# Flamingo gated cross-attention block followed by a top-two mixture-of-experts layer

A Trainium2 kernel in raw Bass, and a series of changes to it. Each change is traced through the code, then its result is given.

The kernel normalises 8 batches of 256 tokens, runs cross-attention over context and tokens for 16 units (two per batch), adds the gated result to `xs`, and routes each token to two of eight experts through `slots_dram`. Each engine has its own program; in the main phase PE, ACT, DVE and Pool walk a software pipeline of ticks with `SL = 16` slots, where `due` and `batch_due` decide which stage of which unit or batch an engine issues. Slots fix the order within one engine only, and semaphores order the engines against each other. Bank 7 of `PS` is shared in turn by `OT`, `MISC`, `LOGITS` and `POS`, so every PE write there must follow the DVE and ACT reads of the previous use. SP, ACT and Pool issue the DMAs that fill the stacked operands `kst` and `qst`, and Pool issues those that clear the slots and scatter the routed rows.

## The inputs

The reference program's inputs, by name, type and shape:

~~~text
x: float32 [8, 256, 128]
ctx_1024: float32 [8, 64, 128]
g_xattn: float32 [1]
g_ffn: float32 [1]
L0_xattn_Wq: float32 [128, 128]
L0_xattn_Wkv: float32 [128, 256]
L0_xattn_Wout: float32 [128, 128]
L0_xattn_bout: float32 [128]
L0_ffn_Wg: float32 [128, 8]
L0_ffn_bg: float32 [8]
L0_ffn_W1: float32 [8, 128, 512]
L0_ffn_W2: float32 [8, 128, 512]
L0_ffn_W3: float32 [8, 512, 128]
~~~

## The kernel

This version passes the check below. Parts that the changes do not touch are left out, as marked.

~~~python
import concourse.bass as bass
from concourse import mybir
from contextlib import ExitStack
def flamingo_gated_block(nc, x, ctx, g_xattn, g_ffn, wq, wk, wv, wout, bout, wg, bg, w1, w2, w3,
                         slots_dram, answers_dram, out):
    fp32, bf16 = mybir.dt.float32, mybir.dt.bfloat16
    i32, u32 = mybir.dt.int32, mybir.dt.uint32
    ALU = mybir.AluOpType
    ACT = mybir.ActivationFunctionType
    AX = mybir.AxisListType
    B, N, D = x.shape
    M = ctx.shape[1]
    HEADS, HD = 16, 8
    PAIRS = HEADS // 2
    UP = 4
    UNITS = 2 * B
    KEYS = M + N
    T = B * N
    TILES = T // 128
    GROUPS = ((0, 1), (1, 1), (2, 2), (4, 2), (6, 2))
    GROUP_OF = [g for g, (_, n) in enumerate(GROUPS) for _ in range(n)]
    STORES = B // 2
    E, _, H = w1.shape
    HC = H // 128
    TOPK = 2
    CAP = int(T / E * 1.25)
    SLOTS = E * CAP
    ST_TILES = (CAP + 127) // 128
    LAST = CAP - 128 * (ST_TILES - 1)
    SCALE = float(HD) ** -0.5
    QROW = 6 * HD
    KROWS = 64
    QPART = (0, 0, 0, 1, 1, 2)
    KPART = (0, 1, 2, 0, 1, 0)
    VB = 18
    VBLKS = 3 * PAIRS * 2
    VW = 32
    ROW = D + 2
    NEVER = 1 << 22
    MASKED = -1e30
    CLEAR = 5
    EPS = 1e-5
    es = ExitStack()
    with es:
        def sb(name, shape, dt=fp32):
            return es.enter_context(nc.sbuf_tensor(name, shape, dt))
        def sem(name):
            return es.enter_context(nc.semaphore(name))
        PS = es.enter_context(nc.psum_tensor("PS", [128, 8, 512], fp32))
# ... lines 50 to 119 left out
        def keys_of(r, g):
            b0, n = GROUPS[g]
            return kst[r, b0 * PAIRS * KEYS:(b0 + n) * PAIRS * KEYS].rearrange("p (g b k) -> p g b k", g=PAIRS, b=n)
        def queries_of(r, g):
            b0, n = GROUPS[g]
            return qst[r, b0 * PAIRS * N:(b0 + n) * PAIRS * N].rearrange("p (g b n) -> p g b n", g=PAIRS, b=n)
        kf = kst[:, :].bitcast(fp32)
        o = 0
        def room(n):
            nonlocal o
            o += n
            return kf[:, o - n:o]
# ... lines 132 to 140 left out
        def vblock(b, chunk, pair, par):
            v0 = ((b * 3 + chunk) * 2 * PAIRS + 2 * pair + par) * VB
            return vp[:, v0:v0 + VW]
        def vplaces(p0, p1, b, chunk, n):
            v = vp[p0:p1, (b * 3 + chunk) * 2 * PAIRS * VB:(b * 3 + chunk + n) * 2 * PAIRS * VB]
            return bass.AP(tensor=v.tensor, offset=v.offset,
                           ap=[v.ap[0], [2 * VB, n * PAIRS], [VB + HD + 1, 2], [1, HD]])
        def vones(p0, p1, b, chunk, par, n):
            v = vp[p0:p1, (b * 3 + chunk) * 2 * PAIRS * VB + par * VB + 9 * par + HD:
                   (b * 3 + chunk) * 2 * PAIRS * VB + par * VB + 9 * par + HD + 1]
            return bass.AP(tensor=v.tensor, offset=v.offset,
                           ap=[v.ap[0], [3 * 2 * PAIRS * VB, B - b], [2 * VB, n * PAIRS]])
        w_in = sem("w_in")
        x_in = [sem(f"x_in{g}") for g in range(len(GROUPS))]
        ctx_in = sem("ctx_in")
        small_in = sem("small_in")
        zeros_set = sem("zeros_set")
        vp_zeroed = sem("vp_zeroed")
        vp_set = sem("vp_set")
        fixed_in = [sem(f"fixed_in{i}") for i in range(2)]
        consts = sem("consts")
        cast = sem("cast")
        bias_scaled = sem("bias_scaled")
        bias_added = sem("bias_added")
        dram_zero = sem("dram_zero")
        stat = sem("stat")
# ... lines 167 to 212 left out
        lab_ready = sem("lab_ready")
        d01_ready = sem("d01_ready")
        e01_done = sem("e01_done")
        pos_ready = sem("pos_ready")
        wts_done = sem("wts_done")
        dest_ready = sem("dest_ready")
        sent = [sem(f"sent{i}") for i in range(2)]
        wx_in = [sem(f"wx_in{i}") for i in range(2)]
        w3_in = [sem(f"w3_in{i}") for i in range(2)]
        ex_in = [sem(f"ex_in{e}") for e in range(E)]
        xT_ready = sem("xT_ready")
        xT_done = sem("xT_done")
        h_ready = sem("h_ready")
# ... lines 226 to 228 left out
        yr_done = sem("yr_done")
        added = sem("added")
        stored = sem("stored")
        S_ROUTE = 7
        S_WTS = 5
        S_STAT = 2 * TILES
        N_CONSTS = 17
        EVERY, BATCHES = range(UNITS), range(B)
        SL = 16
        AT_S1 = -2 * SL
        AT_MAX = -2 * SL + 2
        AT_SPLIT = -SL
        AT_MT = -SL + 3
        AT_MROW = -SL + 4
        AT_S2 = 0
        AT_EXP = 1
        AT_SEL = (9, 17)
        AT_PV = tuple(SL + 5 + 2 * i for i in range(5))
        AT_OTS = SL + 15
        AT_OT = 2 * SL + 1
        AT_INV = 2 * SL + 3
        AT_NORM = 2 * SL + 4
        AT_ATTT = 2 * SL + 6
        AT_ATTC = 2 * SL + 8
        AT_PROJ = 2 * SL + 10
        AT_X1 = 2 * SL + 12
        AT_STAT = (2 * SL + 13, 2 * SL + 15)
        AT_RSTD = 2 * SL + 15
        AT_TOK = 3 * SL + 2
        AT_H2T = 3 * SL + 6
        AT_H2C = 3 * SL + 8
        AT_LG = 3 * SL + 10
        AT_TOP = (3 * SL + 12, 3 * SL + 13, 3 * SL + 15, 4 * SL, 4 * SL + 1, 4 * SL + 3, 4 * SL + 5, 4 * SL + 6)
        AT_E01 = 4 * SL + 4
        AT_POS = 4 * SL + 13
        AT_DEST = (4 * SL + 8, 4 * SL + 15, 5 * SL, 5 * SL + 1, 5 * SL + 2)
        AT_SENT = (5 * SL + 4, 5 * SL + 6, 5 * SL + 12, 5 * SL + 20)
        def due(tick, slot, at):
            n = SL * tick + slot - at
            return n // SL if n % SL == 0 else None
        def batch_due(tick, slot, at):
            U = due(tick, slot, at)
            return U // 2 if U in EVERY and U % 2 else None
        O = PS[:, 6, 0:N]
        MT = PS[0:4 * UP, 6, N:2 * N]
        OT = PS[:, 7, 0:N].rearrange("p (t j c) -> p t j c", t=2, j=UP)
        MISC = PS[:, 7, N:2 * N]
        LOGITS = PS[:, 7, 0:2 * E].rearrange("p (t e) -> p t e", e=E)
        POS = PS[:, 7, 2 * E:4 * E].rearrange("p (t e) -> p t e", e=E)
        PT_COLS = ((64, 320, 0), (320, 512, 64), (0, 64, 192))
        def place(U):
            b = U // 2
            return GROUP_OF[b], b - GROUPS[GROUP_OF[b]][0], UP * (U % 2)
        block = es.enter_context(nc.Block())
        def load_q(eng, g, par, r, landed):
            row = 64 * par + HD * r
            b0, n = GROUPS[g]
            eng.wait_ge((q1_done, q2_done, q3_done)[QPART[r]], b0 + n)
            eng.dma_start(queries_of(slice(row, row + HD), g).rearrange("p g b n -> p g (b n)"),
                          qp[64 * par:64 * par + 64, QPART[r], b0:b0 + n, :].rearrange("p b n -> p (b n)")
                          ).then_inc(landed, 16)
        def load_k(eng, g, par, r, landed):
            row = 64 * par + HD * r
            b0, n = GROUPS[g]
            eng.wait_ge((k1_done, k2_done, k3_done)[KPART[r]], b0 + n)
            eng.dma_start(keys_of(slice(row, row + HD), g).rearrange("p g b k -> p g (b k)"),
                          kp[64 * par:64 * par + 64, KPART[r], b0:b0 + n, :].rearrange("p b k -> p (b k)")
                          ).then_inc(landed, 16)
        def load_part(eng, load, parts_, g, part, landed):
            for r in range(6):
                if parts_[r] == part:
                    load(eng, g, 0, r, landed)
                    load(eng, g, 1, r, landed)
        def load_quarter(eng, g, quarter):
            load, parts_ = ((load_q, QPART), (load_k, KPART))[quarter // 2]
            for part in ((0,), (1, 2))[quarter % 2]:
                load_part(eng, load, parts_, g, part, stack_in[g])
        def stacked(eng, g):
            eng.wait_ge(stack_in[g], 16 * (24 if g else 16))
            if g == 0:
                eng.wait_ge(stack_pool, 16 * 8)
        @block.sync
        def _(sp):
            def load_tokens(g):
                b0, n = GROUPS[g]
                sp.dma_start(xs[:, 2 * b0:2 * (b0 + n), :], x_tiles(x)[:, 2 * b0:2 * (b0 + n), :]).then_inc(x_in[g], 16)
# ... lines 315 to 319 left out
            load_tokens(4)
            for s, w in ((gx, g_xattn.partition_broadcast(128)), (gf, g_ffn.partition_broadcast(128)), (wgs, wg),
                         (bg2[:, 0, :], bg.partition_broadcast(128)), (bg2[:, 1, :], bg.partition_broadcast(128)),
                         (wos, wout), (bb, bout.partition_broadcast(128))):
                sp.dma_start(s[:, :], w).then_inc(small_in, 16)
            sp.wait_ge(consts, 5)
            sp.wait_ge(zeros_set, 1)
            for g0, g1 in ((0, 1), (1, len(GROUPS))):
                b0, b1 = GROUPS[g0][0], sum(GROUPS[g1 - 1])
                for par in range(2):
                    rows_ = slice(64 * par + QROW, 64 * par + KROWS)
                    fv = fill[:, :]
                    sp.dma_start(kst[rows_, b0 * PAIRS * KEYS:b1 * PAIRS * KEYS].rearrange("p (a k) -> p a k", k=4 * KEYS),
                                 bass.AP(tensor=fv.tensor, offset=fv.offset,
                                         ap=[fv.ap[0], [0, (b1 - b0) * PAIRS // 4], [1, 4 * KEYS]])
                                 ).then_inc(fixed_in[g0], 16)
                    zv = zeros[0:KROWS - QROW, :]
                    sp.dma_start(qst[rows_, b0 * PAIRS * N:b1 * PAIRS * N].bitcast(fp32)
                                 .rearrange("p (a k) -> p a k", k=256),
                                 bass.AP(tensor=zv.tensor, offset=zv.offset,
                                         ap=[zv.ap[0], [0, (b1 - b0) * PAIRS * N // 512], [1, 256]])
                                 ).then_inc(fixed_in[g0], 16)
                if g0 == 0:
                    load_part(sp, load_q, QPART, 0, 0, stack_in[0])
                    load_part(sp, load_k, KPART, 0, 0, stack_in[0])
                    load_part(sp, load_q, QPART, 0, 2, stack_in[0])
                    load_part(sp, load_k, KPART, 0, 2, stack_in[0])
                    load_quarter(sp, 1, 0)
                    load_quarter(sp, 1, 2)
            def load_maxima(U):
                gp, i, g0 = place(U)
                sp.wait_ge(mrow_done, U + 1)
                for par in range(2):
                    row = 64 * par + QROW
                    sp.dma_start(queries_of(slice(row, row + 2), gp)[:, g0:g0 + UP, i, :],
                                 mrow[2 * UP * par:2 * UP * par + 2 * UP, U % 2, :]).then_inc(m_in[U % 2], 16)
            def load_expert(e):
                if e >= 2:
                    sp.wait_ge(h_ready, HC * (e - 1))
                sp.dma_start(w1s[:, e % 2, :], w1[e]).then_inc(wx_in[e % 2], 16)
                sp.dma_start(w2s[:, e % 2, :], w2[e]).then_inc(wx_in[e % 2], 16)
                if e >= 2:
                    sp.wait_ge(yo_ready, e - 1)
                sp.dma_start(w3s[:, e % 2, :, :], w3[e].rearrange("(c p) d -> p c d", p=128)
                             ).then_inc(w3_in[e % 2], 16)
            def store_tokens(g):
                sp.wait_ge(x1_done, 2 * g + 2)
                sp.dma_start(x_tiles(out)[:, 4 * g:4 * g + 4, :], xs[:, 4 * g:4 * g + 4, :]).then_inc(stored, 16)
            load_quarter(sp, 2, 0)
# ... lines 369 to 383 left out
            for i in range(2):
                sp.wait_ge(sent[i], 16 * 4 * B // 2)
            sp.wait_ge(st_ready, UP * UNITS)
            for e in range(E):
                r0 = e * CAP
# ... lines 389 to 398 left out
        def _(pool):
            nc.gpsimd.memset(ident[:, :], 0.0).then_inc(consts, 1)
            pool.wait_ge(consts, 1)
            nc.gpsimd.affine_select(out=ident[:, :], in_=ident[:, :], compare_op=ALU.not_equal, fill=1.0, base=0,
                                    pattern=[[-1, 128]], channel_multiplier=1).then_inc(consts, 1)
            nc.gpsimd.memset(half[:, :], -0.5).then_inc(consts, 1)
            nc.gpsimd.memset(fill[:, :], 0.0).then_inc(consts, 1)
            pool.wait_ge(consts, 4)
            nc.gpsimd.memset(fill[0:2, :], -1.0).then_inc(consts, 1)
            def rstd_of(g):
                b0, n = GROUPS[g]
                t0, t1 = 2 * b0, 2 * (b0 + n)
                pool.wait_ge(stat, 2 * t1)
                nc.gpsimd.tensor_scalar(veps[:, t0:t1], mv[:, t0:t1, 1], 1.0, EPS, ALU.mult, ALU.add
                                        ).then_inc(eps_added, 1)
                pool.wait_ge(eps_added, g + 1)
                nc.gpsimd.tensor_tensor(rstd[:, t0:t1], veps[:, t0:t1], half[:, 0:t1 - t0], ALU.pow
                                        ).then_inc(rstd_ready, 1)
            def third_parts(b):
                pool.wait_ge(q2_done, b + 1)
                nc.gpsimd.tensor_tensor(qp[:, 2, b, :], rq[b % 3], qp[:, 1, b, :], ALU.subtract).then_inc(q3_done, 1)
                pool.wait_ge(k2_done, b + 1)
                nc.gpsimd.tensor_tensor(kp[:, 2, b, :], rk[b % 3], kp[:, 1, b, :], ALU.subtract).then_inc(k3_done, 1)
            rstd_of(0)
            nc.gpsimd.memset(maskb[:, :], 0.0).then_inc(consts, 1)
            nc.gpsimd.memset(ones[:, :], 1.0).then_inc(consts, 1)
            nc.gpsimd.memset(halves[:, :, :], 0.0).then_inc(consts, 1)
            nc.gpsimd.memset(blank[:, :, :], 0.0).then_inc(consts, 1)
            rstd_of(1)
            pool.wait_ge(consts, 9)
            for i, p0 in enumerate((0, 64)):
                if i:
                    pool.wait_ge(consts, 11)
                mv_, hv = maskb[p0:p0 + 64, :], halves[p0:p0 + 64, :, :]
                nc.gpsimd.affine_select(out=mv_, in_=mv_, compare_op=ALU.is_ge, fill=MASKED, base=0,
                                        pattern=[[-1, 128]], channel_multiplier=1).then_inc(consts, 1)
                nc.gpsimd.affine_select(out=hv, in_=hv, compare_op=ALU.not_equal, fill=1.0, base=0,
                                        pattern=[[64, 2], [-1, 128]], channel_multiplier=1).then_inc(consts, 1)
            pool.wait_ge(consts, 13)
            pool.wait_ge(vp_zeroed, 2)
            for par in range(2):
                nc.gpsimd.memset(vones(0, 128, 0, 0, par, 2), 1.0).then_inc(vp_set, 1)
            pool.wait_ge(vp_set, 2)
            for par in range(2):
                nc.gpsimd.memset(vones(64, 128, 0, 2, par, 1), 1.0).then_inc(vp_set, 1)
            pool.wait_ge(vp_set, 4)
            rstd_of(2)
            load_part(pool, load_q, QPART, 0, 1, stack_pool)
# ... lines 447 to 452 left out
            nc.gpsimd.affine_select(out=tri[:, :], in_=ones[:, :], compare_op=ALU.is_ge, fill=0.0, base=0,
                                    pattern=[[1, 128]], channel_multiplier=-1).then_inc(consts, 1)
            nc.gpsimd.iota(iotak[:, :, :], pattern=[[0, 4], [1, E]], base=0, channel_multiplier=0,
                           allow_small_or_imprecise_dtypes=True).then_inc(consts, 1)
            nc.gpsimd.iota(rows[:, :, :, :, D:D + 1].rearrange("p b k t c -> p (b k t) c").bitcast(i32),
                           pattern=[[2 * 128, B], [0, TOPK], [128, 2], [0, 1]], base=0,
                           channel_multiplier=1).then_inc(consts, 1)
            nc.gpsimd.iota(blank[:, :, D:D + 1].bitcast(i32), pattern=[[0, CLEAR], [0, 1]], base=NEVER,
                           channel_multiplier=0).then_inc(consts, 1)
            pool.wait_ge(small_in, 16 * 7)
            pool.wait_ge(tanh_done, 1)
            nc.gpsimd.tensor_scalar(bb[:, :], bb[:, :], tgx[:, 0:1], None, ALU.mult).then_inc(bias_scaled, 1)
            def add_bias(b):
                if b == 0:
                    pool.wait_ge(bias_scaled, 1)
                    pool.wait_ge(xn_ready, B)
                bv = bb[:, :]
                xv = xs[:, 2 * b:2 * b + 2, :]
                nc.gpsimd.tensor_tensor(xv, xv, bass.AP(tensor=bv.tensor, offset=bv.offset,
                                                        ap=[bv.ap[0], [0, 2], [1, D]]), ALU.add
                                        ).then_inc(bias_added, 1)
            def clear_slots(n):
                if n == 0:
                    pool.wait_ge(consts, N_CONSTS)
                nc.gpsimd.dma_start(slots_dram.rearrange("(p n) c -> p n c", p=128)[:, CLEAR * n:CLEAR * n + CLEAR, :],
                                    blank[:, :, :]).then_inc(dram_zero, 16)
            def select(U, i):
                pool.wait_ge(exp_done, 2 * UP * U + UP * (i + 1))
                v = pt[:, U % 2, UP * i:UP * i + UP, :]
                last = v[:, :, 0:128].rearrange("p h (c q) -> p h c q", c=2)
                nc.gpsimd.affine_select(out=last, in_=last, compare_op=ALU.is_ge, fill=0.0, base=64,
                                        pattern=[[0, UP], [0, 2], [1, 64]], channel_multiplier=-1).then_inc(sel_done, 1)
                mid = v[:, :, 320:448]
                nc.gpsimd.affine_select(out=mid, in_=mid, compare_op=ALU.is_ge, fill=0.0, base=0,
                                        pattern=[[0, UP], [1, 128]], channel_multiplier=-1).then_inc(sel_done, 1)
            def norm_batch(b):
                pool.wait_ge(stat, S_STAT + 4 * (b + 1))
                nc.gpsimd.tensor_scalar(veps2[:, b % 2, :], mv2[:, b % 2, :, 1], 1.0, EPS, ALU.mult, ALU.add
                                        ).then_inc(eps_added, 1)
                pool.wait_ge(eps_added, len(GROUPS) + b + 1)
                nc.gpsimd.tensor_tensor(rstd2[:, b % 2, :], veps2[:, b % 2, :], half[:, 0:2], ALU.pow
                                        ).then_inc(rstd_ready, 1)
            def send_rows(b, n):
                k, t = n // 2, n % 2
                if n == 0:
                    if b == 0:
                        pool.wait_ge(dram_zero, 16 * (SLOTS // 128 // CLEAR))
                    pool.wait_ge(dest_ready, b + 1)
                    pool.wait_ge(row1_done, b + 1)
                nc.gpsimd.indirect_dma_start(
                    out=slots_dram, out_offset=bass.IndirectOffsetOnAxis(
                        ap=dest[:, b % 2, 2 * t + k:2 * t + k + 1], axis=0),
                    in_=rows[:, b, k, t, :], in_offset=None,
                    bounds_check=SLOTS - 1, oob_is_err=False).then_inc(sent[b % 2], 16)
            for tick in range(-1, UNITS + 7):
                for slot in range(SL):
                    if slot == 4 and tick + 1 in BATCHES:
                        add_bias(tick + 1)
                    if slot == 5 and 0 <= tick < SLOTS // 128 // CLEAR:
                        clear_slots(tick)
                    for i in range(2):
# ... lines 514 to 521 left out
            for e in range(E):
                if e == 0:
                    pool.wait_ge(stored, 16 * STORES)
                else:
                    pool.wait_ge(added, 16 * ST_TILES * e)
                for s in range(ST_TILES):
                    pool.wait_ge(yr_done, ST_TILES * e + s + 1)
                    n = 128 if s < ST_TILES - 1 else LAST
                    nc.gpsimd.indirect_dma_start(
# ... lines 531 to 535 left out
        def _(act):
# ... lines 537 to 539 left out
            act.dma_start(xs[:, 4:8, :], x_tiles(x)[:, 4:8, :]).then_inc(x_in[2], 16)
            act.wait_ge(zeros_set, 1)
            v0 = B // 2 * VBLKS * VB
            nz = (B * VBLKS * VB + VW - v0) // 16
# ... lines 544 to 549 left out
            def tokens_turned(b):
                act.wait_ge(tr_ready, b + 1)
                nc.scalar.copy(hcat[:, b, M:KEYS], PS[:, b % 2, 0:N]).then_inc(hT_ready, 1)
# ... lines 553 to 578 left out
            def maxima_row(U):
                act.wait_ge(mT_ready, U + 1)
                if U >= 2:
                    act.wait_ge(m_in[U % 2], 32 * (U // 2))
                nc.scalar.copy(mrow[:, U % 2, :], MT).then_inc(mrow_done, 1)
            def exponentials(U, h):
                n = 2 * UP * U + h
                if h == 0 and U >= 2:
                    act.wait_ge(pv_done, U - 1)
                act.wait_ge(st_ready, n // 2 + 1)
                nc.scalar.activation(pt[:, U % 2, h, :], PS[:, 4 + h % 2, :], ACT.Exp, scale=SCALE
                                     ).then_inc(exp_done, 1)
            def values_out(V):
                act.wait_ge(pv_done, V + 1)
                if V == 0:
                    act.wait_ge(q3_done, B)
                    act.wait_ge(k3_done, B)
                if V >= 2:
                    act.wait_ge(oT_ready, V - 1)
                nc.scalar.copy(ots[:, V % 2, :], O).then_inc(ot_done, 1)
            def attention_out(b):
                act.wait_ge(attT_ready, b + 1)
                if b >= 1:
                    act.wait_ge(y_ready, b)
                nc.scalar.copy(attT, MISC).then_inc(attT_done, 1)
            def tokens_turned_again(b):
                act.wait_ge(h2T_ready, b + 1)
                nc.scalar.copy(h2t, MISC).then_inc(h2T_done, 1)
                nc.scalar.copy(rows[:, b, 1, :, 0:D], rows[:, b, 0, :, 0:D]).then_inc(row1_done, 1)
            for tick in range(-1, UNITS + 7):
                for slot in range(SL):
                    for h in range(2 * UP):
                        if (U := due(tick, slot, AT_EXP + 4 * (h // 2) + h % 2)) in EVERY:
                            exponentials(U, h)
                    if (U := due(tick, slot, AT_MROW)) in EVERY:
                        maxima_row(U)
# ... lines 615 to 625 left out
            def tokens_in(e):
                act.wait_ge(xT_ready, e + 1)
                if e >= 2:
                    act.wait_ge(h_ready, HC * (e - 1))
                nc.scalar.copy(xT[:, e % 2, :], PS[:, e % 2, 0:CAP]).then_inc(xT_done, 1)
# ... lines 631 to 641 left out
        def _(dve):
            nc.vector.memset(zeros[:, :], 0.0).then_inc(zeros_set, 1)
            nc.vector.memset(vp[:, 0:B // 2 * VBLKS * VB], 0.0).then_inc(vp_zeroed, 1)
            def stats_of(g):
# ... lines 646 to 655 left out
            def norm_tokens(b):
                dve.wait_ge(rstd_ready, GROUP_OF[b] + 1)
                if b >= 2:
                    dve.wait_ge(tr_ready, b - 1)
                for i in range(2):
                    t = 2 * b + i
                    c = nc.vector.tensor_scalar(xn[b % 2][:, i, :], xs[:, t, :], mv[:, t, 0:1], rstd[:, t:t + 1],
                                                ALU.subtract, ALU.mult)
                c.then_inc(xn_ready, 1)
# ... lines 665 to 683 left out
            for b in range(B):
# ... lines 685 to 687 left out
                if b < 2:
                    stats_of(3 + b)
            def maxima(U, p):
                n = UP * U + p
                dve.wait_ge(s_ready, n + 1)
                a = 2 * (n % 2)
                nc.vector.tensor_reduce(mx[:, U % 2, 0, 2 * p:2 * p + 2], PS[:, a:a + 2, 0:192], axis=AX.X, op=ALU.max)
                nc.vector.tensor_reduce(mx[:, U % 2, 1, 2 * p:2 * p + 2], PS[:, a:a + 2, 192:512], axis=AX.X,
                                        op=ALU.max).then_inc(max_done, 1)
            def split_maxima(U, step):
                m = mx[:, U % 2, :, :].rearrange("p t (g q) -> p t q g", q=2)
                if step == 0:
                    dve.wait_ge(max_done, UP * (U + 1))
                    if U >= 2:
                        dve.wait_ge(mT_ready, U - 1)
                    nc.vector.tensor_copy(mxb[:, U % 2, :, :, 0, :], m).then_inc(split_done, 1)
                if step == 1:
                    dve.wait_ge(split_done, 2 * U + 1)
                    nc.vector.tensor_tensor(mxb[:, U % 2, :, :, 1, :], m, mxb[:, U % 2, :, :, 0, :], ALU.subtract
                                            ).then_inc(split_done, 1)
            def invert(V):
                dve.wait_ge(oT_ready, V + 1)
                nc.vector.reciprocal(rec[:, :, :, :], OT[:, :, :, HD:2 * HD + 2:HD + 1]).then_inc(rec_done, 1)
# ... lines 711 to 723 left out
            def tokens_norm(b, step):
                base = S_STAT + 4 * b
                if step == 0:
# ... lines 727 to 731 left out
                    nc.vector.scalar_tensor_tensor(v, MISC.rearrange("p (t d) -> p t d", t=2), tgx[:, 0:1], v,
                                                   ALU.mult, ALU.add).then_inc(x1_done, 1)
                if step == 1:
                    dve.wait_ge(x1_done, b + 1)
                    for i in range(2):
                        nc.vector.bn_stats(stats[:, i, :], xs[:, 2 * b + i, :]).then_inc(stat, 1)
# ... lines 738 to 741 left out
            def tokens_out(b):
                dve.wait_ge(rstd_ready, len(GROUPS) + b + 1)
                for i in range(2):
                    c = nc.vector.tensor_scalar(rows[:, b, 0, i, 0:D], xs[:, 2 * b + i, :], mv2[:, b % 2, i, 0:1],
                                                rstd2[:, b % 2, i:i + 1], ALU.subtract, ALU.mult)
                c.then_inc(h2_ready, 1)
            def top_two(b, step):
                r = S_ROUTE * b
                if step == 0:
                    dve.wait_ge(lg_ready, b + 1)
                    nc.vector.tensor_tensor(lg[:, :, :], LOGITS, bg2[:, :, :], ALU.add).then_inc(route, 1)
                if step == 1:
                    dve.wait_ge(route, r + 1)
                    for t in range(2):
                        c = nc.vector.max(top[:, t, :], lg[:, t, :])
                    c.then_inc(route, 1)
                if step == 2:
                    dve.wait_ge(route, r + 2)
                    for t in range(2):
                        c = nc.vector.max_index(topi[:, t, :], top[:, t, :], lg[:, t, :])
                    c.then_inc(route, 1)
                    nc.vector.tensor_tensor(d01[:, :], top[:, :, 1], top[:, :, 0], ALU.subtract).then_inc(d01_ready, 1)
                if step == 3:
                    dve.wait_ge(route, r + 3)
                    nc.vector.tensor_copy(idxf[:, :].rearrange("p (t k) -> p t k", t=2), topi[:, :, 0:TOPK]
                                          ).then_inc(route, 1)
                if step == 4:
                    dve.wait_ge(route, r + 4)
                    iv = idxf[:, :]
                    nc.vector.tensor_tensor(oh[:, :, :], iotak[:, :, :],
                                            bass.AP(tensor=iv.tensor, offset=iv.offset, ap=[iv.ap[0], [1, 4], [0, E]]),
                                            ALU.is_equal).then_inc(route, 1)
                if step == 5:
                    dve.wait_ge(route, r + 5)
                    ov = oh[:, :, :].rearrange("p (t k) e -> p t k e", k=TOPK)
                    if b >= 2:
                        dve.wait_ge(pos_ready, b - 1)
                    nc.vector.tensor_tensor(lab[:, b % 2, :, :], ov[:, :, 0, :], ov[:, :, 1, :], ALU.add
                                            ).then_inc(lab_ready, 1)
                if step == 6:
                    dve.wait_ge(lab_ready, b + 1)
                    nc.vector.tensor_tensor(run1[:, :], run[:, b % 2, :], lab[:, b % 2, 0, :], ALU.add
                                            ).then_inc(route, 1)
                if step == 7:
                    dve.wait_ge(route, r + 6)
                    if b >= 1:
                        dve.wait_ge(pos_ready, b)
                    nc.vector.tensor_tensor(run[:, (b + 1) % 2, :], run1[:, :], lab[:, b % 2, 1, :], ALU.add
                                            ).then_inc(route, 1)
            def destinations(b, step):
                wr = S_WTS * b
                if step == 0:
                    dve.wait_ge(e01_done, b + 1)
                    nc.vector.tensor_scalar(s01[:, :], e01[:, :], 1.0, None, ALU.add).then_inc(wts_done, 1)
                if step == 1:
                    dve.wait_ge(wts_done, wr + 1)
                    nc.vector.reciprocal(rows[:, b, 0, :, D + 1], s01[:, :]).then_inc(wts_done, 1)
                    dve.wait_ge(pos_ready, b + 1)
                    pv = POS
                    nc.vector.tensor_tensor(ohp[:, :, :].rearrange("p (t k) e -> p t k e", k=TOPK),
                                            bass.AP(tensor=pv.tensor, offset=pv.offset,
                                                    ap=[pv.ap[0], [E, 2], [0, TOPK], [1, E]]),
                                            oh[:, :, :].rearrange("p (t k) e -> p t k e", k=TOPK),
                                            ALU.mult).then_inc(wts_done, 1)
                if step == 2:
                    dve.wait_ge(wts_done, wr + 3)
                    nc.vector.tensor_tensor(rows[:, b, 1, :, D + 1], rows[:, b, 0, :, D + 1], e01[:, :], ALU.mult)
                    nc.vector.tensor_reduce(posk[:, :], ohp[:, :, :], axis=AX.X, op=ALU.add).then_inc(wts_done, 1)
                if step == 3:
                    dve.wait_ge(wts_done, wr + 4)
                    nc.vector.tensor_scalar(over[:, :], posk[:, :], float(CAP), float(NEVER), ALU.is_gt, ALU.mult)
                    nc.vector.scalar_tensor_tensor(slotf[:, :], idxf[:, :], float(CAP), posk[:, :], ALU.mult, ALU.add
                                                   ).then_inc(wts_done, 1)
                if step == 4:
                    dve.wait_ge(wts_done, wr + 5)
                    if b >= 2:
                        dve.wait_ge(sent[b % 2], 16 * 4 * (b // 2))
                    nc.vector.scalar_tensor_tensor(dest[:, b % 2, :], slotf[:, :], -1.0, over[:, :], ALU.add, ALU.add
                                                   ).then_inc(dest_ready, 1)
            dve.wait_ge(consts, N_CONSTS)
            for tick in range(-2, UNITS + 7):
                for slot in range(SL):
                    for step in range(2):
                        if (U := due(tick, slot, AT_SPLIT + step)) in EVERY:
                            split_maxima(U, step)
                    for p in range(UP):
                        if (U := due(tick, slot, AT_MAX + 4 * p)) in EVERY:
                            maxima(U, p)
                    if (U := due(tick, slot, AT_INV)) in EVERY:
                        invert(U)
                    if (U := due(tick, slot, AT_NORM)) in EVERY:
                        normalize(U)
                    if (b := batch_due(tick, slot, AT_X1)) in BATCHES:
                        tokens_norm(b, 0)
                    for step in range(2):
                        if (b := batch_due(tick, slot, AT_STAT[step])) in BATCHES:
                            tokens_norm(b, step + 1)
                    if (b := batch_due(tick, slot, AT_TOK)) in BATCHES:
                        tokens_out(b)
                    for step in range(8):
                        if (b := batch_due(tick, slot, AT_TOP[step])) in BATCHES:
                            top_two(b, step)
                    for step in range(5):
                        if (b := batch_due(tick, slot, AT_DEST[step])) in BATCHES:
                            destinations(b, step)
            def gated(e, c):
                n = HC * e + c
                dve.wait_ge(gate_done, n + 1)
                nc.vector.tensor_tensor(hid[:, e % 2, c, :], PS[:, 4 + n % 2, 0:CAP], gate[:, n % 2, :],
                                        ALU.mult).then_inc(hid_done, 1)
# ... lines 852 to 867 left out
        def _(pe):
            def transpose(src, n, bank):
                for i in range(n):
                    c = nc.tensor.transpose(PS[:, bank, 128 * i:128 * i + 128], src[:, i, :], ident[:, :])
                return c
            def turn_tokens_in(b):
                pe.wait_ge(xn_ready, b + 1)
                if b >= 2:
                    pe.wait_ge(hT_ready, b - 1)
                transpose(xn[b % 2], 2, b % 2).then_inc(tr_ready, 1)
            pe.wait_ge(consts, 2)
            pe.wait_ge(ctx_in, 16)
            transpose(ctxs, 4, 7).then_inc(ctxT_ready, 1)
# ... lines 881 to 902 left out
            def scores(U, p):
                gp, i, g0 = place(U)
                n = UP * U + p
                if p == 0 and U % 2 == 0 and i == 0:
                    stacked(pe, gp)
                    if gp < 2:
                        pe.wait_ge(fixed_in[gp], 16 * 4)
                if n >= 2:
                    pe.wait_ge(max_done, n - 1)
                a = 2 * (n % 2)
                heads = []
                for par in range(2):
                    heads.append((PS[:, a + par, :], slice(64 * par, 64 * par + KROWS), slice(64 * par, 64 * par + 64)))
# ... lines 916 to 950 left out
            def values(V, step):
                b, g0 = V // 2, UP * (V % 2)
                if step == 0:
                    pe.wait_ge(sel_done, 4 * (V + 1))
                    if V >= 1:
                        pe.wait_ge(ot_done, V)
                    pe.wait_ge(mrow_done, min(V + 3, UNITS))
                chunk = step // 2
                c0, c1, q0 = PT_COLS[chunk]
# ... lines 960 to 979 left out
            def turn_values(V):
                pe.wait_ge(ot_done, V + 1)
                if V >= 1:
                    pe.wait_ge(att_done, V)
                if V % 2 == 0 and V >= 2:
                    pe.wait_ge(x1_done, V // 2)
                if V % 2 == 0 and V >= 4:
                    pe.wait_ge(wts_done, S_WTS * (V // 2 - 2) + 3)
                if V % 2 and V >= 3:
                    pe.wait_ge(route, S_ROUTE * ((V - 3) // 2) + 1)
                for t in range(2):
                    c = nc.tensor.transpose(PS[:, 7, 128 * t:128 * t + 128], ots[:, V % 2, 128 * t:128 * t + 128],
                                            ident[:, :])
                c.then_inc(oT_ready, 1)
            def turn_attention(b):
                pe.wait_ge(att_done, 2 * b + 2)
                for t in range(2):
                    c = nc.tensor.transpose(MISC[:, 128 * t:128 * t + 128], att[:, b % 2, t, :], ident[:, :])
                c.then_inc(attT_ready, 1)
            def project(b):
                pe.wait_ge(attT_done, b + 1)
                if b == 0:
                    pe.wait_ge(small_in, 16 * 7)
                for t in range(2):
                    c = nc.tensor.matmul(MISC[:, 128 * t:128 * t + 128], attT[:, 128 * t:128 * t + 128], wos[:, :],
                                         start=True, stop=True)
                c.then_inc(y_ready, 1)
            def turn_tokens(b):
                pe.wait_ge(h2_ready, b + 1)
                pe.wait_ge(att_done, min(2 * b + 3, UNITS))
                if b >= 1:
                    pe.wait_ge(wts_done, S_WTS * (b - 1) + 3)
                for t in range(2):
                    c = nc.tensor.transpose(MISC[:, 128 * t:128 * t + 128], rows[:, b, 0, t, 0:D], ident[:, :])
                c.then_inc(h2T_ready, 1)
            def logits(b):
                pe.wait_ge(h2T_done, b + 1)
                for t in range(2):
                    c = nc.tensor.matmul(LOGITS[:, t, :], h2t[:, 128 * t:128 * t + 128], wgs[:, :],
                                         start=True, stop=True)
                c.then_inc(lg_ready, 1)
            def positions(b):
                pe.wait_ge(lab_ready, b + 1)
                pe.wait_ge(route, S_ROUTE * b)
                pe.wait_ge(x1_done, min(b + 2, B))
                cur, rn = lab[:, b % 2, :, :], run[:, b % 2, :]
                nc.tensor.matmul(POS[:, 0, :], tri[:, :], cur[:, 0, :], start=True, stop=False)
                nc.tensor.matmul(POS[:, 0, :], ones[:, :], rn, start=False, stop=True)
                nc.tensor.matmul(POS[:, 1, :], tri[:, :], cur[:, 1, :], start=True, stop=False)
                nc.tensor.matmul(POS[:, 1, :], ones[:, :], cur[:, 0, :], start=False, stop=False)
                nc.tensor.matmul(POS[:, 1, :], ones[:, :], rn, start=False, stop=True).then_inc(pos_ready, 1)
            pe.wait_ge(consts, N_CONSTS)
            pe.wait_ge(cast, 1)
            pe.wait_ge(rq_done, B)
            pe.wait_ge(rk_done, B)
            for tick in range(-2, UNITS + 7):
                for slot in range(SL):
                    for p in range(UP):
                        if (U := due(tick, slot, AT_S2 + 4 * p)) in EVERY:
                            scores_t(U, p)
                        if (U := due(tick, slot, AT_S1 + 4 * p)) in EVERY:
                            scores(U, p)
# ... lines 1042 to 1058 left out
            def turn(e):
                pe.wait_ge(ex_in[e], 32)
                if e >= 2:
                    pe.wait_ge(xT_done, e - 1)
                for s in range(ST_TILES):
                    n = 128 if s < ST_TILES - 1 else LAST
                    c = nc.tensor.transpose(PS[:, e % 2, 128 * s:128 * s + n], ex[0:n, e, s, 0:D], ident[0:n, 0:n])
                c.then_inc(xT_ready, 1)
# ... lines 1067 to 1100 left out
def x_tiles(ap):
    return ap.rearrange("b (t p) d -> p (b t) d", p=128)
def kernel(x, ctx_1024, g_xattn, g_ffn, L0_xattn_Wq, L0_xattn_Wkv, L0_xattn_Wout, L0_xattn_bout,
# ... lines 1104 to 1108 left out
    def by_parity(w):
        return _np.asarray(w).reshape(128, 8, 2, 8).transpose(0, 2, 3, 1).reshape(128, 128)
# ... lines 1111 to 1116 left out
    for name, a in ins.items():
        a = _np.ascontiguousarray(a)
        arrays[f"in_{name}"] = a
        args[name] = nc.dram_tensor(f"in_{name}", a.shape, _mybir.dt.from_np(a.dtype), kind="ExternalInput").ap()
    fp32 = _mybir.dt.float32
    args["slots_dram"] = nc.dram_tensor("slots", (8 * 320, 130), fp32, kind="Internal").ap()
    args["answers_dram"] = nc.dram_tensor("answers", (2 * 2048, 128), fp32, kind="Internal").ap()
    args["out"] = nc.dram_tensor("out_0", (8, 256, 128), fp32, kind="ExternalOutput").ap()
# ... lines 1125 to 1128 left out
~~~

## The check

Each version is built for the chip and then run in the instruction-level simulator with its race detector on. The run must end, and the outputs must be finite and agree with the reference within bounds. A version can fail by a data race (a PSUM bank conflict among them), a semaphore race, a deadlock, NaN or inf, wrong values, a read of memory that it has not written, or a refusal by the build. The simulator fills memory that was never written with NaN and refuses most reads of bytes that still belong to an earlier tile.

## Change 1, to the kernel above

~~~diff
--- before.py
+++ after.py
@@ -1021,7 +1021,6 @@
             def positions(b):
                 pe.wait_ge(lab_ready, b + 1)
                 pe.wait_ge(route, S_ROUTE * b)
-                pe.wait_ge(x1_done, min(b + 2, B))
                 cur, rn = lab[:, b % 2, :, :], run[:, b % 2, :]
                 nc.tensor.matmul(POS[:, 0, :], tri[:, :], cur[:, 0, :], start=True, stop=False)
                 nc.tensor.matmul(POS[:, 0, :], ones[:, :], rn, start=False, stop=True)
@@ -1032,7 +1031,7 @@
             pe.wait_ge(cast, 1)
             pe.wait_ge(rq_done, B)
             pe.wait_ge(rk_done, B)
-            for tick in range(-2, UNITS + 7):
+            for tick in range(-2, UNITS + 5):
                 for slot in range(SL):
                     for p in range(UP):
                         if (U := due(tick, slot, AT_S2 + 4 * p)) in EVERY:
~~~

The change removes the `x1_done` wait from `positions` and ends the PE engine's main loop two ticks earlier, at `UNITS + 5`. Two things are to be checked: whether `tokens_norm` has finished reading `MISC` for batch `b + 1` before `positions(b)` writes `POS` in the same bank of `PS`, and whether every PE stage of the last batch falls due inside the shortened loop.

`MISC` is `PS[:, 7, N:2 * N]`, and `POS` covers columns 16 to 31 of the same bank, both on all 128 partitions. A batch stage falls at its constant plus `SL * (2b + 1)`. For batch 1, `project` writes `MISC` in tick 5, slot 10, and DVE reads it in `tokens_norm(1, 0)` in slot 12. PE issues `positions(0)` for slot 13 of that tick.

Its remaining waits are `lab_ready` at 1, given by `top_two(0, 5)` in slot 3, and `route` at 0, which holds from the start. The `max_done` wait of `scores` in slot 12 asks only for the maxima of slot 6. None of these asks for more than DVE work queued ahead of the `MISC` read, so PE can write `POS` while that read is unfinished.

The last PE stage is `AT_POS = 4 * SL + 13`. Batch 7 reaches it in tick 19, and `range(-2, UNITS + 5)` runs through tick 20, so no stage is lost. The unordered read and write share bank 7 and its quadrants, where the hardware does not arbitrate.

Verdict: it fails with a data race.

Result: the version failed with a data race.

~~~text
PsumBankConflict: PSUM bank conflict (core 0): PE WRITE(PS) and the earlier DVE READ(PS) both use PSUM bank 7, partitions 0-31, and nothing orders them: the earlier instruction is DVE instruction #176 and engine PE is only synchronized with DVE instructions through #171. Two engines may not access one 2048-byte PSUM bank within the same 32-partition quadrant at the same time, reads included and whether or not their bytes overlap (here partitions 0-127 on DVE and 0-127 on PE): the bank is one single-ported RAM per partition and the hardware does not arbitrate. On trn2 the NEFF runs to completion and NRT reports TRAINIUM_NC_ERROR_TYPE_PSUM_COLLISION (NRT_EXEC_COMPLETED_WITH_ERR, code 1004), a colliding read can return corrupted data and a colliding Activation or DVE write is mostly dropped; measured for every pairing of a PE write, an Activation read or write and a DVE read or write in one block, clean across quadrants and across banks. Order the two with a semaphore wait, or put them on different banks. (neuron-cc's scheduler fences such pairs, in a pass concourse does not run; Tile serializes the accesses to each PSUM bank.)
[cut]
~~~

## Change 2, to the kernel above

~~~diff
--- before.py
+++ after.py
@@ -237,7 +237,7 @@
         SL = 16
         AT_S1 = -2 * SL
         AT_MAX = -2 * SL + 2
-        AT_SPLIT = -SL
+        AT_SPLIT = -SL + 1
         AT_MT = -SL + 3
         AT_MROW = -SL + 4
         AT_S2 = 0
@@ -255,14 +255,14 @@
         AT_STAT = (2 * SL + 13, 2 * SL + 15)
         AT_RSTD = 2 * SL + 15
         AT_TOK = 3 * SL + 2
-        AT_H2T = 3 * SL + 6
-        AT_H2C = 3 * SL + 8
-        AT_LG = 3 * SL + 10
-        AT_TOP = (3 * SL + 12, 3 * SL + 13, 3 * SL + 15, 4 * SL, 4 * SL + 1, 4 * SL + 3, 4 * SL + 5, 4 * SL + 6)
-        AT_E01 = 4 * SL + 4
-        AT_POS = 4 * SL + 13
-        AT_DEST = (4 * SL + 8, 4 * SL + 15, 5 * SL, 5 * SL + 1, 5 * SL + 2)
-        AT_SENT = (5 * SL + 4, 5 * SL + 6, 5 * SL + 12, 5 * SL + 20)
+        AT_H2T = 3 * SL + 4
+        AT_H2C = 3 * SL + 6
+        AT_LG = 3 * SL + 8
+        AT_TOP = 3 * SL + 9
+        AT_E01 = 3 * SL + 12
+        AT_POS = 3 * SL + 13
+        AT_DEST = 3 * SL + 14
+        AT_SENT = (4 * SL + 4, 4 * SL + 6, 4 * SL + 12, 4 * SL + 20)
         def due(tick, slot, at):
             n = SL * tick + slot - at
             return n // SL if n % SL == 0 else None
@@ -504,7 +504,7 @@
                         ap=dest[:, b % 2, 2 * t + k:2 * t + k + 1], axis=0),
                     in_=rows[:, b, k, t, :], in_offset=None,
                     bounds_check=SLOTS - 1, oob_is_err=False).then_inc(sent[b % 2], 16)
-            for tick in range(-1, UNITS + 7):
+            for tick in range(-1, UNITS + 5):
                 for slot in range(SL):
                     if slot == 4 and tick + 1 in BATCHES:
                         add_bias(tick + 1)
@@ -605,7 +605,7 @@
                 act.wait_ge(h2T_ready, b + 1)
                 nc.scalar.copy(h2t, MISC).then_inc(h2T_done, 1)
                 nc.scalar.copy(rows[:, b, 1, :, 0:D], rows[:, b, 0, :, 0:D]).then_inc(row1_done, 1)
-            for tick in range(-1, UNITS + 7):
+            for tick in range(-1, UNITS + 5):
                 for slot in range(SL):
                     for h in range(2 * UP):
                         if (U := due(tick, slot, AT_EXP + 4 * (h // 2) + h % 2)) in EVERY:
@@ -819,14 +819,14 @@
                     nc.vector.scalar_tensor_tensor(dest[:, b % 2, :], slotf[:, :], -1.0, over[:, :], ALU.add, ALU.add
                                                    ).then_inc(dest_ready, 1)
             dve.wait_ge(consts, N_CONSTS)
-            for tick in range(-2, UNITS + 7):
+            for tick in range(-2, UNITS + 5):
                 for slot in range(SL):
+                    for p in range(UP):
+                        if (U := due(tick, slot, AT_MAX + 4 * p)) in EVERY:
+                            maxima(U, p)
                     for step in range(2):
                         if (U := due(tick, slot, AT_SPLIT + step)) in EVERY:
                             split_maxima(U, step)
-                    for p in range(UP):
-                        if (U := due(tick, slot, AT_MAX + 4 * p)) in EVERY:
-                            maxima(U, p)
                     if (U := due(tick, slot, AT_INV)) in EVERY:
                         invert(U)
                     if (U := due(tick, slot, AT_NORM)) in EVERY:
@@ -839,10 +839,10 @@
                     if (b := batch_due(tick, slot, AT_TOK)) in BATCHES:
                         tokens_out(b)
                     for step in range(8):
-                        if (b := batch_due(tick, slot, AT_TOP[step])) in BATCHES:
+                        if (b := batch_due(tick, slot, AT_TOP + step // 2)) in BATCHES:
                             top_two(b, step)
                     for step in range(5):
-                        if (b := batch_due(tick, slot, AT_DEST[step])) in BATCHES:
+                        if (b := batch_due(tick, slot, AT_DEST + step)) in BATCHES:
                             destinations(b, step)
             def gated(e, c):
                 n = HC * e + c
@@ -983,10 +983,8 @@
                     pe.wait_ge(att_done, V)
                 if V % 2 == 0 and V >= 2:
                     pe.wait_ge(x1_done, V // 2)
-                if V % 2 == 0 and V >= 4:
-                    pe.wait_ge(wts_done, S_WTS * (V // 2 - 2) + 3)
                 if V % 2 and V >= 3:
-                    pe.wait_ge(route, S_ROUTE * ((V - 3) // 2) + 1)
+                    pe.wait_ge(wts_done, S_WTS * ((V - 3) // 2) + 3)
                 for t in range(2):
                     c = nc.tensor.transpose(PS[:, 7, 128 * t:128 * t + 128], ots[:, V % 2, 128 * t:128 * t + 128],
                                             ident[:, :])
@@ -1021,7 +1019,6 @@
             def positions(b):
                 pe.wait_ge(lab_ready, b + 1)
                 pe.wait_ge(route, S_ROUTE * b)
-                pe.wait_ge(x1_done, min(b + 2, B))
                 cur, rn = lab[:, b % 2, :, :], run[:, b % 2, :]
                 nc.tensor.matmul(POS[:, 0, :], tri[:, :], cur[:, 0, :], start=True, stop=False)
                 nc.tensor.matmul(POS[:, 0, :], ones[:, :], rn, start=False, stop=True)
@@ -1032,7 +1029,7 @@
             pe.wait_ge(cast, 1)
             pe.wait_ge(rq_done, B)
             pe.wait_ge(rk_done, B)
-            for tick in range(-2, UNITS + 7):
+            for tick in range(-2, UNITS + 5):
                 for slot in range(SL):
                     for p in range(UP):
                         if (U := due(tick, slot, AT_S2 + 4 * p)) in EVERY:
~~~

The change moves the routing stages up to a tick earlier, shortens four loops, reorders `split_maxima` and `maxima`, and alters waits in `turn_values` and `positions`. Two things are to be checked: whether `turn_values` overwrites `LOGITS` and `POS` only after their last reads in `top_two` and `destinations`, and whether `positions` writes `POS` while no other engine is accessing bank 7 of `PS`.

`turn_values(V)` runs in tick V + 2, slot 1, and overwrites columns 0 to 255 of bank 7. Batch b now writes `LOGITS` in tick 2b + 4, slot 8; `top_two` reads it from slot 9, and `destinations(b, 1)` reads `POS` in slot 15. Up to batch 6 the next overwrite is `turn_values(2b + 3)`, which waits for `wts_done` at `S_WTS * b + 3`. Each batch gives five increments, and the third is attached to the multiplication that reads `POS`. That read follows the `LOGITS` read through `route`, `lab_ready` and `pos_ready`, so both are finished.

`positions(b)` stands in tick 2b + 4, slot 13. Before it, `turn_tokens(b)` has waited for `att_done` at 2b + 3 (16 for the last batch), `logits(b)` for ACT's copy of `MISC` through `h2T_done`, and `lab_ready` follows the `LOGITS` read. Batch b + 1 first writes `MISC` in `turn_attention`, tick 2b + 5, slot 6, so `tokens_norm(b + 1, 0)` cannot be reading yet. The latest stage, `4 * SL + 20`, puts batch 7 in tick 20, which the loops include.

Verdict: it passes the check.

Result: the version passed the check.

## Change 3, to the kernel above

~~~diff
--- before.py
+++ after.py
@@ -157,7 +157,7 @@
         zeros_set = sem("zeros_set")
         vp_zeroed = sem("vp_zeroed")
         vp_set = sem("vp_set")
-        fixed_in = [sem(f"fixed_in{i}") for i in range(2)]
+        fixed_in = [sem(f"fixed_in{g}") for g in range(len(GROUPS))]
         consts = sem("consts")
         cast = sem("cast")
         bias_scaled = sem("bias_scaled")
@@ -216,6 +216,7 @@
         pos_ready = sem("pos_ready")
         wts_done = sem("wts_done")
         dest_ready = sem("dest_ready")
+        halfway = sem("halfway")
         sent = [sem(f"sent{i}") for i in range(2)]
         wx_in = [sem(f"wx_in{i}") for i in range(2)]
         w3_in = [sem(f"w3_in{i}") for i in range(2)]
@@ -232,7 +233,7 @@
         S_ROUTE = 7
         S_WTS = 5
         S_STAT = 2 * TILES
-        N_CONSTS = 17
+        N_CONSTS = 16
         EVERY, BATCHES = range(UNITS), range(B)
         SL = 16
         AT_S1 = -2 * SL
@@ -263,6 +264,12 @@
         AT_POS = 4 * SL + 13
         AT_DEST = (4 * SL + 8, 4 * SL + 15, 5 * SL, 5 * SL + 1, 5 * SL + 2)
         AT_SENT = (5 * SL + 4, 5 * SL + 6, 5 * SL + 12, 5 * SL + 20)
+        LATE = B - 2
+        LATE_TOP = tuple(3 * SL + 12 + i // 2 for i in range(8))
+        LATE_E01 = 3 * SL + 14
+        LATE_POS = 3 * SL + 15
+        LATE_DEST = (3 * SL + 15, 4 * SL, 4 * SL + 1, 4 * SL + 1, 4 * SL + 2)
+        LATE_SENT = ((4 * SL + 3, 4 * SL + 4, 4 * SL + 20, 4 * SL + 21), (4 * SL + 3, 4 * SL + 4, 4 * SL + 5, 4 * SL + 6))
         def due(tick, slot, at):
             n = SL * tick + slot - at
             return n // SL if n % SL == 0 else None
~~~

The change makes `fixed_in` one semaphore per group, adds the semaphore `halfway` and several `LATE` constants, and lowers `N_CONSTS` from 17 to 16. Two things are to be checked: whether the iota into `blank` has completed before `clear_slots` sends `blank` to `slots_dram`, and whether the increments on each `fixed_in[g0]` reach the count for which `scores` waits on `fixed_in[gp]`.

The last four `consts` increments belong to `tri` (14), `iotak` (15), `rows` (16) and `blank` (17). At `N_CONSTS = 16` the wait in `clear_slots` no longer names the iota into `blank`. After that iota Pool issues the `tensor_scalar` on `bb`, over all 128 partitions, which increments `bias_scaled`. `add_bias(0)` waits for `bias_scaled` at 1 in tick -1, slot 4, and `clear_slots(0)` comes in tick 0, slot 5.

The Trainium skill's page GPSIMD Engine Reference states that a core starts an instruction when its share of the previous one is done, and that completion needs all eight cores. The scaling's completion therefore includes the iota's, and `blank` is ready for the DMA. PE and DVE also wait for 16, which covers `tri`, `ones` and `iotak`.

The fill loop indexes `fixed_in` with `g0` equal to 0 and 1. Each pass issues two DMAs for each of two `par` values, so each semaphore gets 4 × 16 = 64, exactly the `16 * 4` that `scores` awaits for `gp < 2`. Entries 2 to 4, `halfway` and the `LATE` names have no printed user.

Verdict: it passes the check.

Result: the version passed the check.

## Change 4, on top of change 2

~~~diff
--- before.py
+++ after.py
@@ -504,7 +504,7 @@
                         ap=dest[:, b % 2, 2 * t + k:2 * t + k + 1], axis=0),
                     in_=rows[:, b, k, t, :], in_offset=None,
                     bounds_check=SLOTS - 1, oob_is_err=False).then_inc(sent[b % 2], 16)
-            for tick in range(-1, UNITS + 5):
+            for tick in range(-1, UNITS + 7):
                 for slot in range(SL):
                     if slot == 4 and tick + 1 in BATCHES:
                         add_bias(tick + 1)
@@ -1005,8 +1005,6 @@
             def turn_tokens(b):
                 pe.wait_ge(h2_ready, b + 1)
                 pe.wait_ge(att_done, min(2 * b + 3, UNITS))
-                if b >= 1:
-                    pe.wait_ge(wts_done, S_WTS * (b - 1) + 3)
                 for t in range(2):
                     c = nc.tensor.transpose(MISC[:, 128 * t:128 * t + 128], rows[:, b, 0, t, 0:D], ident[:, :])
                 c.then_inc(h2T_ready, 1)
~~~

The change lengthens the pool engine's main loop to `UNITS + 7` ticks and removes the `wts_done` wait from `turn_tokens`. Two things are to be checked: whether an earlier PE wait already holds `turn_tokens(b)` until `destinations(b - 1)` has read `POS` in bank 7 of `PS`, and whether the added pool ticks issue no instruction or wait beyond those the kernel needs.

`turn_tokens(b)` runs on PE in tick 2b + 4, slot 4. In tick 2b + 3, slot 1, the same engine runs `turn_values(2b + 1)`. For b of at least 1 that V is odd and at least 3, so it waits for `wts_done` at `S_WTS * ((V - 3) // 2) + 3`, which is `S_WTS * (b - 1) + 3`: 3 for b = 1 and 33 for b = 7. This is the very count that the deleted line asked for. It is given by the multiplication in `destinations(b - 1, 1)` that reads `POS`. PE has passed that wait before it comes to `turn_tokens(b)`, so the bank is free of that read.

The Pool loop gains ticks 21 and 22. `add_bias` needs `tick + 1` in `BATCHES`, that is 0 to 7, and `clear_slots` needs a tick below 2560 // 128 // 5 = 4. The largest Pool constant is `4 * SL + 20`; in tick 21, slot 4, it gives U = 16, and `EVERY` ends at 15. Smaller constants give a larger U still. No stage falls due there, so the added ticks issue nothing.

Verdict: it passes the check.

Result: the version passed the check.
